# A change to a kernel

A Trainium2 kernel in raw Bass. Each change is traced through the code before it is run; then its result is given, and at the end why.

## The inputs

From the reference program:

~~~python
kernel_name = 'mk_adaln_d2_jaxref_r8_0ae4ef'
~~~

The reference program's inputs, by name, type and shape:

~~~text
L0_attn_x: float32 [4, 1024, 128]
L0_attn_Wxproj: float32 [96, 128]
L0_attn_Wdt: float32 [1, 64]
L0_attn_bdt: float32 [1]
L0_attn_Wxs: float32 [16, 128]
L0_attn_A_log: float32 [1, 16]
L0_attn_Wout: float32 [128, 16]
L0_attn_Dp: float32 [128]
L0_ffn_Wg: float32 [16, 128]
L0_ffn_W1: float32 [16, 128, 128]
L0_ffn_b1: float32 [16, 128]
L0_ffn_W2: float32 [16, 128, 128]
L0_ffn_b2: float32 [16, 128]
L0_ffn_W3: float32 [16, 128, 128]
L0_ffn_b3: float32 [16, 128]
L0_c: float32 [4, 128]
L0_wmod: float32 [128, 768]
L1_attn_Wq: float32 [128, 128]
L1_attn_Wk: float32 [128, 128]
L1_attn_Wv: float32 [128, 128]
L1_attn_Wo: float32 [128, 128]
L1_attn_rel_emb: float32 [32, 16]
L1_ffn_ln1_w: float32 [128]
L1_ffn_ln1_b: float32 [128]
L1_ffn_q_w: float32 [128, 128]
L1_ffn_q_b: float32 [128]
L1_ffn_k_w: float32 [128, 128]
L1_ffn_k_b: float32 [128]
L1_ffn_v_w: float32 [128, 128]
L1_ffn_v_b: float32 [128]
L1_ffn_o_w: float32 [128, 128]
L1_ffn_o_b: float32 [128]
L1_ffn_ln2_w: float32 [128]
L1_ffn_ln2_b: float32 [128]
L1_ffn_router_w: float32 [128, 16]
L1_ffn_fc1_w: float32 [16, 128, 512]
L1_ffn_fc1_b: float32 [16, 512]
L1_ffn_fc2_w: float32 [16, 512, 128]
L1_ffn_fc2_b: float32 [16, 128]
L1_c: float32 [4, 128]
L1_wmod: float32 [128, 768]
~~~

## The kernel

This version passes the check below. Parts that the changes do not touch are left out, as marked.

~~~python
from contextlib import ExitStack
import concourse.bass as bass
from concourse import mybir
F32 = mybir.dt.float32
BF16 = mybir.dt.bfloat16
I32 = mybir.dt.int32
ALU = mybir.AluOpType
ACT = mybir.ActivationFunctionType
AX = mybir.AxisListType
P = 128
B, L, D = 4, 1024, 128
TOK = B * L
NT = TOK // P
TB = L // P
CH = 512
# ... lines 16 to 19 left out
SP = 32
E = 16
H, HD = 16, 8
HG = 4
NG = H // HG
VA = HD + 1
# ... lines 26 to 32 left out
C_ID, C_TRI, C_MA, C_MB = 0, 128, 256, 384
# ... lines 34 to 40 left out
        self.eng, self.sem, self.at, self.base = eng, sem, 0, 0
# ... lines 42 to 49 left out
def load_and_modulate(nc, k, m):
    with ExitStack() as c:
# ... lines 52 to 63 left out
        chain = nc.alloc_semaphore("mod_chain")
# ... lines 65 to 119 left out
def measure(nc, k, src, tiles):
    for t in tiles:
        ins = nc.vector.bn_stats(k.stats[:, t, :], src[:, t, :])
    return ins
# ... lines 124 to 137 left out
def normalise(nc, k, tag, src, dst, scale_of, shift_of, loads, measured=0):
    QT = CH // P
    SLOTS = 4
    with ExitStack() as c:
        def sb(name, shape, dt=F32):
            return c.enter_context(nc.sbuf_tensor(tag + name, shape, dt))
        mean, var, rstd, dif, shift = (sb(n, [P, NT]) for n in ("mean", "var", "rstd", "dif", "shift"))
        xn = sb("xn", [P, SLOTS, QT, D])
        var_ready, sd_ready, chain, rstd_ready, dve_xn, pool_xn, turned, kept = (
            nc.alloc_semaphore(tag + n) for n in ("var_r", "sd", "chain", "rstd", "dve_xn", "pool_xn", "turned", "kept"))
# ... lines 148 to 194 left out
def scan_sublayer(nc, k, m):
    with ExitStack() as c:
        def sb(name, shape, dt=F32):
            return c.enter_context(nc.sbuf_tensor("ss_" + name, shape, dt))
# ... lines 199 to 207 left out
        loaded, dtw, dtw_kept, proj, chain, act_done, y_ready, aready = (
            nc.alloc_semaphore("ss_" + n) for n in
# ... lines 210 to 220 left out
        with nc.Block() as block:
            @block.tensor
            def _(pe):
# ... lines 224 to 236 left out
                for t in range(NT):
                    b, bank = t // TB, t // 4
# ... lines 239 to 300 left out
def first_mixture(nc, k, m, by_distance):
    GR, PER, TOPG, TOPK, ROUTE = 4, E // 4, 2, 4, 2.5
    with ExitStack() as c:
        def sb(name, shape, dt=F32):
            return c.enter_context(nc.sbuf_tensor("gm_" + name, shape, dt))
# ... lines 306 to 320 left out
        (gate_in, loaded, logits, sig, chain, w_ready, w_turned, wT_ready, b2_done, y_begun, up, silu, prod, down,
         added, gated_step) = (
            nc.alloc_semaphore("gm_" + n) for n in
# ... lines 324 to 526 left out
def attention_inputs(nc, m, a, c):
    def sb(name, shape):
        return c.enter_context(nc.sbuf_tensor(a.tag + name, shape, F32))
    a.w, a.bias, a.vb = sb("w", [P, 3, D]), sb("bias", [P, 2]), sb("vb", [P, D])
    a.w_in = nc.alloc_semaphore(a.tag + "w_in")
    a.loads = [nc.alloc_semaphore(a.tag + f"loads{g}") for g in range(NG)]
    def loads(sp):
        sp.dma_start(a.w[:], m[a.tag + "w"]).then_inc(a.w_in, 16)
        sp.dma_start(a.bias[:], m[a.tag + "bias"]).then_inc(a.w_in, 16)
        sp.dma_start(a.vb[:], m[a.tag + "vb"].broadcast_to([P, D])).then_inc(a.w_in, 16)
        if a.causal:
            sp.dma_start(a.ob[:].rearrange("p b d -> p (b d)"), m["ca_ob"].broadcast_to([P, D])).then_inc(a.w_in, 16)
    return loads
def projection(nc, k, a):
# ... lines 541 to 548 left out
    stored = [nc.alloc_semaphore(tag + f"stored{s}") for s in range(2)]
    part1, rest1, part2, rest2 = (
        [nc.alloc_semaphore(tag + f"{n}{o}") for o in "qk"] for n in ("part1_", "rest1_", "part2_", "rest2_"))
# ... lines 552 to 554 left out
    def sync(sp):
        for b in range(B):
            for n in range(3):
                for o in range(2):
                    sp.wait_ge((part1, part2, rest2)[n][o], PER * (b + 1))
                    sp.dma_start(a.qk[o, :, n if o else 2 - n, :, b * L:(b + 1) * L],
                                 parts[:, b % 2, o, n, :]).then_inc(stored[b % 2], 16)
            if b == 1:
                sp.wait_ge(stored[0], 6 * 16)
                load_operands(sp, k, a, 0, 0)
        for s in range(2):
            sp.wait_ge(stored[s], B // 2 * 6 * 16)
# ... lines 567 to 585 left out
    def scalar(act):
        act.wait_ge(halved, 2)
        for i in range(NCH + 1):
            for o in range(2):
                if i < NCH:
                    act.wait_ge(done, 2 * i + o + 1)
                    if i >= 2 * PER:
                        act.wait_ge(stored[i // PER % 2], i // (2 * PER) * 6 * 16)
# ... lines 594 to 599 left out
        for s in range(2):
            act.wait_ge(stored[s], B // 2 * 6 * 16)
# ... lines 602 to 611 left out
    def vector(dve):
        dve.wait_ge(loaded, (4 if a.causal else 3) * 16)
        nc.vector.tensor_scalar(w[:, 0, :], w[:, 0, :], HD ** -0.5, None, ALU.mult).then_inc(halved, 1)
        nc.vector.tensor_scalar(bias[:, 0:1], bias[:, 0:1], HD ** -0.5, None, ALU.mult).then_inc(halved, 1)
        nc.vector.memset(a.v[:, :, :, HD:VA], 1.0).then_inc(ones_set, 1)
# ... lines 617 to 633 left out
ROWS = 6 * HD
NLOAD = 12 * 16
def load_operands(sp, k, a, b, g):
    for base in range(2):
        for o in range(2):
            row = 64 * base
            for n in (3, 2, 1):
                start = a.qk[o, g * HG + base, 3 - n if o == 0 else 0, :, bass.ds(b * L, L)]
                rows = bass.AP(start.tensor, start.offset, [[TOK, n * HD], [2 * 3 * HD * TOK, 2], [1, L]])
                slot = (k.qop, k.kop)[o][row:row + n * HD, g, :, :]
                sp.dma_start(slot, rows).then_inc(a.loads[g], 16)
                row += n * HD
def attend(nc, k, m, a):
    causal, tag = a.causal, a.tag + "at_"
    RING = 16
    RP = RING // HG
    LAG = 2
# ... lines 651 to 654 left out
    NU = B * NG
    NPAIR = HG // 2
    HB = CH // P
# ... lines 658 to 662 left out
        for half in range(2):
# ... lines 664 to 670 left out
    PIECES = pieces()
    NP_ = len(PIECES)
    NB_ = NP_ * HG
    NQ_ = NP_ * NPAIR
    half_of = [half for half, segs in PIECES]
    last_of = {half: max(n for n in range(NP_) if half_of[n] == half) for half in range(2)}
# ... lines 677 to 685 left out
        half, segs = PIECES[n]
# ... lines 687 to 729 left out
    ITEMS = turn_list()
    turned_at = {(u, half): x for x, (u, half, t) in enumerate(ITEMS) if t is None}
    reduced_by = {(u, half): max(x for x, it in enumerate(ITEMS) if it[:2] == (u, half) and it[2]) for u in range(NU) for half in range(2)}
    def plan():
# ... lines 734 to 745 left out
        for u, half, t in ITEMS:
# ... lines 747 to 768 left out
        for s in range(NU * NQ_):
            u, n, pair = s // NQ_, s % NQ_ // NPAIR, s % NPAIR
# ... lines 771 to 776 left out
            if pair == 0 and n in (LAG, last_of[0] + 1 + LAG):
                act += 0.59
            for _ in range(2):
                act = max(act, pe + 0.2) + 0.117 + width(n) * 0.000835
                exped.append(act)
            vn = (n - LAG) % NP_
            values = value_cost(vn, pair)
            due = exped[e + 3 - NBANK] + 0.1 if e + 3 >= NBANK else pe
            while x < len(ITEMS) and ITEMS[x][0] <= u + 1:
                cost = top_cost(ITEMS[x][2])
                ready = read[x - 2] + 0.1
                if ITEMS[x][2] is None:
                    ready = max(ready, read[reduced_by[ITEMS[x][:2]]] + 0.35)
                late = now[s] - due_at[x]
                if (late < LATE or not s // NQ_) and (ready > pe + 0.05 or late < 0 and pe + cost[0] + values > due):
                    break
                put(s)
            pe += values
# ... lines 795 to 803 stand in the diff
        def sem(name):
            return nc.alloc_semaphore(tag + name)
        qop, kop, loads, m_wo = k.qop, k.kop, a.loads, m[a.tag + "wo"]
        top = sb("top", [P, 2, 2, 2, NPAIR, HB])
        negm = sb("negm", [HG * HB, 2, P], BF16)
        ring = a.ring = sb("ring", [P, RING, CH])
        a.low = sb("low", [P, 2 * 3 * TB * HG * 32])
# ... lines 811 to 825 stand in the diff
                                "pv_done", "o_copied", "vs_zero", "vs_ready"))
        A_BANK, B_BANK, O_BANK = 0, 4, 7
        JOINS = 1 if causal else 2
        FLIPS = 0 if causal else H * NEAR // CH
        flipped, near_kept = sem("flipped"), sem("near_kept")
        if FLIPS:
            near_flat = a.near[:].rearrange("p h q -> p (h q)")
        def where(u):
            return u // NG, u % NG
        def slot_of(x):
            return A_BANK + 2 * (x % 2)
        def bank_of(u, t):
            return (u * NB_ + t) % NBANK
        def ring_of(u, n):
            return (u * NP_ + n) % RP
        first = projection(nc, k, a)
        with nc.Block() as block:
            @block.sync
            def _(sp):
                first.sync(sp)
                def largest(u, half):
                    b, g = where(u)
                    sp.wait_ge(a_read, turned_at[u, half] + 1)
                    for pair in range(NPAIR):
                        for base in range(2):
                            row, at = 64 * base + ROWS, (base * NPAIR + pair) * HB
                            sp.dma_start(qop[row:row + 1, g, pair, half * CH:(half + 1) * CH],
                                         negm[at:at + HB, half, :]).then_inc(mrow[g][half], 16)
                def store(u, half):
                    b, g = where(u)
                    sp.wait_ge(o_copied, 2 * u + half + 1)
                    for j in range(HG):
                        sp.dma_start(a.o[b, g * HG + j, :, half * CH:(half + 1) * CH],
                                     osb[32 * j:32 * j + VA, half * CH:(half + 1) * CH]).then_inc(stored[half], 16)
                def load(u):
# ... lines 861 to 892 stand in the diff
                    u, n = s // NQ_, s % NQ_ // NPAIR
                    if s % NQ_ == 0 and u + 2 < NU:
                        load(u + 2)
# ... lines 896 to 912 stand in the diff
                first.tensor(pe)
                def top_turn(x):
                    u, half, t = ITEMS[x]
                    b, g = where(u)
                    slot = slot_of(x)
                    if t is None:
                        if x >= 2:
                            pe.wait_ge(a_read, max(x - 1, reduced_by[u, half] + 1))
                        if half == 1 or not causal:
                            pe.wait_ge(joined, u * JOINS + half * (JOINS - 1) + 1)
                        nc.tensor.transpose(k.ps[0:HG * HB, slot, 0:P], top[:, 0, half, :, :, :].rearrange("p s r i -> p (s r i)"),
                                            k.cst[:, C_ID:C_ID + P]).then_inc(a_filled, 1)
                        return
                    if half == 0:
                        pe.wait_ge(loads[g], (b + 1) * NLOAD)
                    if x >= 2:
                        pe.wait_ge(a_read, x - 1)
                    pair, i, k0, k1 = t
                    diag = causal and k0 <= i * P < k1
                    for s in range(2):
                        rows = slice(64 * s, 64 * s + ROWS)
                        ins = nc.tensor.matmul(k.ps[:, slot + s, 0:k1 - k0], qop[rows, g, pair, i * P:(i + 1) * P],
# ... lines 935 to 937 left out
                    ins.then_inc(a_filled, 1)
                def add_mask(slot, at):
                    for part in range(2):
                        for s in range(2):
                            rows = slice(64 * s, 64 * s + 64)
# ... lines 943 to 945 left out
                def score_pair(u, n, pair):
# ... lines 947 to 949 left out
                    if n == first_of[half] and pair == 0:
                        pe.wait_ge(mrow[g][half], (b + 1) * HG * 16)
                    if u * NB_ + t + 1 >= NBANK:
                        pe.wait_ge(exped, u * NB_ + t + 2 - NBANK)
                    for i, q0, q1, at in segs:
                        for s in range(2):
                            rows = slice(64 * s, 64 * s + ROWS + 1)
# ... lines 957 to 960 left out
                def value_turn(u, n, part):
                    half = half_of[n]
                    parts = value_parts(n)
                    if part == 0:
                        if n == 0:
                            pe.wait_ge(vs_ready, u + 1)
                        if n == first_of[half] and (u or half):
                            pe.wait_ge(o_copied, 2 * u + half)
                        pe.wait_ge(exped, u * NB_ + (n + 1) * HG)
                        if n in NEARS:
                            pe.wait_ge(scaled, u * len(NEARS) + NEARS.index(n) + 1)
                    for x, (var, i, s0, s1, at) in enumerate(parts[part]):
                        for j in range(HG):
                            ins = nc.tensor.matmul(k.ps[32 * j:32 * j + 32, O_BANK, s0 - half * CH:s1 - half * CH],
                                                   vs[:, u % 2, var, i, j, :], ring[:, ring_of(u, n) * HG + j, at:at + s1 - s0],
                                                   start=(n == first_of[half] and part == 0 and x == 0),
                                                   stop=(n == last_of[half] and x == len(parts[part]) - 1 and (part == 1 or not parts[1])),
                                                   skip_group_check=True)
                    if part == 1 or not parts[1]:
                        ins.then_inc(pv_done, 1)
                def flip(f):
                    if f >= NBANK:
# ... lines 983 to 997 stand in the diff
                        flip(x // 2)
                if FLIPS:
                    pe.wait_ge(near_kept, FLIPS)
                for u in range(NU):
                    for n in range(NP_):
                        owner, vn = (u, n - LAG) if n >= LAG else (u - 1, NP_ - LAG + n)
                        for pair in range(NPAIR):
# ... lines 1005 to 1028 stand in the diff
                            pb, pg = where(u - 1)
                            dve.wait_ge(mrow[pg][half], (pb + 1) * HG * 16)
                        nc.vector.tensor_scalar(negm[:, half, :], k.ps[0:HG * HB, slot, 0:P], -1.0, None, ALU.mult).then_inc(a_read, 1)
                        continue
                    pair, i, k0, k1 = t
                    nc.vector.tensor_reduce(top[:, k0 // CH, half, :, pair, i % HB], k.ps[:, slot:slot + 2, 0:k1 - k0],
                                            AX.X, ALU.max).then_inc(a_read, 1)
                    if x == reduced_by[u, half] and (half == 1 or not causal):
                        dve.wait_ge(a_read, x + 1)
# ... lines 1038 to 1077 stand in the diff
                for f in range(FLIPS):
                    act.wait_ge(flipped, f + 1)
                    nc.scalar.copy(near_flat[:, f * CH:(f + 1) * CH], k.ps[:, B_BANK + f % NBANK, :]).then_inc(near_kept, 1)
                def copy_out(u, half):
                    if u:
                        act.wait_ge(stored[half], u * HG * 16)
                    act.wait_ge(pv_done, u * NP_ + last_of[half] + 1)
                    nc.scalar.copy(osb[:, half * CH:(half + 1) * CH], k.ps[:, O_BANK, :]).then_inc(o_copied, 1)
                for u in range(NU):
                    for t in range(NB_):
                        n = t // HG
                        if t == LAG * HG and u:
                            copy_out(u - 1, 1)
                        if t == (last_of[0] + 1 + LAG) * HG:
                            copy_out(u, 0)
                        if t % 2 == 0:
                            act.wait_ge(b_filled, u * NQ_ + t // 2 + 1)
                        if t % HG == 0 and u * NP_ + n >= RP:
                            act.wait_ge(pv_done, u * NP_ + n + 1 - RP)
                        nc.scalar.activation(ring[:, ring_of(u, n) * HG + t % HG, 0:width(n)],
                                             k.ps[:, B_BANK + bank_of(u, t), 0:width(n)], ACT.Exp).then_inc(exped, 1)
                copy_out(NU - 1, 1)
            @block.gpsimd
            def _(pool):
# ... lines 1102 to 1111 left out
                def next_values(u):
                    if u == NU - 1:
                        return
                    if u:
                        pool.wait_ge(pv_done, u * NP_)
                    values(u + 1)
                def select(u, n):
                    pool.wait_ge(exped, u * NB_ + (n + 1) * HG)
                    pool.sem_inc(piece_in, 1)
                    s = ring_of(u, n) * HG
                    for i, q0, q1, at in PIECES[n][1]:
                        if q0 == i * P:
                            w = ring[:, s:s + HG, at:at + P]
                            ins = nc.gpsimd.affine_select(w, w, [[0, HG], [1, P]], ALU.is_ge, 0.0, base=0,
                                                          channel_multiplier=-1)
                    ins.then_inc(scaled, 1)
                def weigh(u, n):
                    i, q0, q1, at = PIECES[n][1][0]
                    lo, hi = near(n)
                    for j in range(HG):
                        pool.wait_ge(exped, u * NB_ + n * HG + j + 1)
                        w = ring[:, ring_of(u, n) * HG + j, lo - q0:hi - q0]
                        ins = nc.gpsimd.tensor_tensor(w, w, a.near[:, u % NG * HG + j, lo - (i - 1) * P:hi - (i - 1) * P], ALU.mult)
                    ins.then_inc(scaled, 1)
# ... lines 1136 to 1141 stand in the diff
                    for n in NEARS:
                        if n == NEARS[len(NEARS) // 2]:
                            next_values(u)
                        if causal:
# ... lines 1146 to 1153 stand in the diff
            return c.enter_context(nc.sbuf_tensor("rb_" + name, shape, F32))
        self.nc, self.k = nc, k
        self.near, self.left, self.right = sb("near", [P, H, NEAR]), sb("left", [P, H]), sb("right", [P, H])
        self.rel, self.top, self.strip = sb("rel", [NBK, H]), sb("top", [H, 1]), sb("strip", [H, STRIP])
        self.rel_in, self.picked, self.top_ready, self.strip_ready, self.strip_out, self.spread = (
            nc.alloc_semaphore("rb_" + n) for n in ("rel_in", "picked", "top", "strip_r", "strip_out", "spread"))
    def load(self, sp, m):
        sp.dma_start(self.rel[:], m["rel_emb"]).then_inc(self.rel_in, 16)
    def spread_out(self, sp):
        dram = self.k.strip_dram
        sp.wait_ge(self.strip_ready, 1)
        sp.dma_start(dram, self.strip[:]).then_inc(self.strip_out, 16)
        sp.wait_ge(self.strip_out, 16)
        sp.dma_start(self.near[:], bass.AP(dram.tensor, 0, [[1, P], [STRIP, H], [1, NEAR]])).then_inc(self.spread, 16)
        sp.dma_start(self.left[:], bass.AP(dram.tensor, STRIP - 1, [[0, P], [STRIP, H]]),
                     allow_slow_non_contiguous=True).then_inc(self.spread, 16)
        sp.dma_start(self.right[:], bass.AP(dram.tensor, 0, [[0, P], [STRIP, H]]),
                     allow_slow_non_contiguous=True).then_inc(self.spread, 16)
        sp.wait_ge(self.spread, 48)
    def pick(self, pe, bank):
        pe.wait_ge(self.rel_in, 16)
        self.nc.tensor.matmul(self.k.ps[0:H, bank, :], self.rel[:], self.k.cst[0:NBK, C_OH:C_OH + STRIP],
                              start=True, stop=True).then_inc(self.picked, 1)
    def largest(self, dve, bank):
        dve.wait_ge(self.picked, 1)
        self.nc.vector.tensor_reduce(self.top[:], self.k.ps[0:H, bank, :], AX.X, ALU.max, negate=True).then_inc(self.top_ready, 1)
    def exps(self, act, bank):
        act.wait_ge(self.top_ready, 1)
        self.nc.scalar.activation(self.strip[:], self.k.ps[0:H, bank, :], ACT.Exp, bias=self.top[:]).then_inc(self.strip_ready, 1)
def biased_attention(nc, k, m, by_distance):
    a = Core()
    a.tag, a.causal = "ba_", False
# ... lines 1186 to 1191 left out
            def sb(name, shape, dt=F32):
                return c.enter_context(nc.sbuf_tensor("ba_" + name, shape, dt))
# ... lines 1194 to 1197 left out
def modulate(nc, k, tag, src, dst, row_scale, row_shift, loads):
    with ExitStack() as c:
        def sb(name, shape, dt=F32):
            return c.enter_context(nc.sbuf_tensor(tag + name, shape, dt))
        mean, var, rstd, dif, shift = (sb(n, [P, NT]) for n in ("mean", "var", "rstd", "dif", "shift"))
        var_ready, sd_ready, chain, rstd_ready, dve_plain, scaled, last_scaled = (
            nc.alloc_semaphore(tag + n) for n in ("var_r", "sd", "chain", "rstd", "dve_plain", "scaled", "last_scaled"))
# ... lines 1205 to 1208 left out
        with nc.Block() as block:
            block.sync(loads)
            @block.vector
            def _(dve):
# ... lines 1213 to 1215 left out
                for b in range(B - 1):
# ... lines 1217 to 1219 left out
                    dve.wait_ge(dve_plain, (b + 1) * TB // 2)
# ... lines 1221 to 1240 left out
def route(nc, k, m, r):
    with ExitStack() as c:
        def sb(name, shape, dt=F32):
            return c.enter_context(nc.sbuf_tensor("ro_" + name, shape, dt))
        wr, trash, ids = r.wr, r.trash, r.ids
        mean, var, rstd, dif, shift = (sb(n, [P, NT]) for n in ("mean", "var", "rstd", "dif", "shift"))
        var_ready, sd_ready, rstd_ready, dve_plain, act_plain = (
            nc.alloc_semaphore("ro_" + n) for n in ("var_r", "sd", "rstd", "dve_plain", "act_plain"))
# ... lines 1249 to 1259 left out
        logits, e_ready, chain, ch_ready, counts, turned, moved = (
            nc.alloc_semaphore("ro_" + n) for n in
            ("logits", "e_ready", "chain", "ch_ready", "counts", "turned", "moved"))
        ex_go, to_ready, ids_set, copied, gated_h = (
            nc.alloc_semaphore("ro_" + n) for n in ("ex_go", "to_ready", "ids_set", "copied", "gated_h"))
# ... lines 1265 to 1270 left out
        with nc.Block() as block:
            block.sync(r.loads)
            @block.tensor
            def _(pe):
                def turn(i):
# ... lines 1276 to 1281 left out
                    ins.then_inc(turned, 1)
# ... lines 1283 to 1298 left out
            def _(act):
# ... lines 1300 to 1302 left out
                for i in range(NCH + 1):
# ... lines 1304 to 1307 left out
                    if i:
                        act.wait_ge(turned, i)
# ... lines 1310 to 1319 left out
            def _(pool):
                pool.wait_ge(loaded, 48)
                for i in range(2):
                    nc.gpsimd.tensor_copy(r.xt[:, i, :, D:D + 1].bitcast(I32), ids[:, i, :].unsqueeze(2)).then_inc(ids_set, 1)
# ... lines 1324 to 1332 left out
            def _(dve):
# ... lines 1334 to 1393 left out
                for b in range(B):
                    h = r.hidden[:, b * TB:(b + 1) * TB, :]
                    xs = k.x[:, b * TB:(b + 1) * TB, :]
                    vec.tensor_tensor(h, h, k.row[:, 2, b:b + 1, :].broadcast_to([P, TB, D]), ALU.mult).then_inc(gated_h, 1)
# ... lines 1398 to 1401 left out
        nc.gpsimd.indirect_dma_start(k.rows_in, bass.IndirectOffsetOnAxis(ap=r.to[:, i, t:t + 1], axis=0),
                                     r.xt[:, i, t, :], None).then_inc(r.sent, 16)
# ... lines 1404 to 1407 left out
def experts(nc, k, m, r):
    QT, FB = CAP // P, FF // P
    with ExitStack() as c:
        def sb(name, shape, dt=F32):
            return c.enter_context(nc.sbuf_tensor("ex_" + name, shape, dt))
        fc1, fc2, b1, b2 = r.fc1, r.fc2, r.b1, r.b2
        xi = sb("xi", [P, 2, QT, D + 1])
        to = sb("to", [P, E, QT, 1], I32)
# ... lines 1416 to 1418 left out
        back = k.qop[:].rearrange("p g a n -> p (g a n)").bitcast(F32).rearrange("p (i n j d) -> p i n j d", i=2, n=4, j=4)
        consts_in = r.consts_in
        turned, xT_ready, up, act_done, down, eo_ready = (
            nc.alloc_semaphore("ex_" + n) for n in
# ... lines 1423 to 1426 left out
        first, both, gated, summed, ids_kept, x_stored = (
            nc.alloc_semaphore("ex_" + n) for n in ("first", "both", "gated", "summed", "ids_kept", "x_stored"))
        with nc.Block() as block:
            @block.gpsimd
            def _(pool):
# ... lines 1432 to 1436 left out
                for n in range(NCH):
# ... lines 1438 to 1440 left out
                    nc.gpsimd.tensor_tensor(y, y, k.row[:, 2, b:b + 1, :].broadcast_to([P, 4, D]), ALU.mult).then_inc(gated, 1)
            @block.sync
            def _(sp):
                def rows(e, s):
                    sp.dma_start(xi[:, s, :, :], k.rows_in[bass.ds(e * CAP, CAP), :].rearrange("(q p) d -> p q d", p=P)).then_inc(x_in[s], 16)
# ... lines 1446 to 1467 left out
                for n in range(NCH):
                    if n >= 4:
                        sp.wait_ge(summed, n - 3)
# ... lines 1471 to 1474 left out
                for n in range(NCH):
                    sp.wait_ge(summed, n + 1)
# ... lines 1477 to 1479 left out
            def _(pe):
                def turn(e, s, n):
# ... lines 1482 to 1486 left out
                    ins.then_inc(turned, 1)
# ... lines 1488 to 1545 left out
            def _(dve):
                dve.wait_ge(consts_in, 32)
                def turned_in(e, s, n):
                    dve.wait_ge(turned, e + 1)
# ... lines 1550 to 1552 left out
                    nc.vector.tensor_copy(to[:, bass.ds(e, 1), :, :].rearrange("p a q b -> p (a q) b"), xi[:, s, :, D:D + 1].bitcast(I32)).then_inc(ids_kept, 1)
# ... lines 1554 to 1561 left out
                def pair(i):
# ... lines 1563 to 1566 left out
                def add(n):
# ... lines 1568 to 1570 left out
                    nc.vector.tensor_tensor(xs, xs, back[:, 1, n % 4, :, :], ALU.add).then_inc(summed, 1)
# ... lines 1572 to 1591 left out
    a.tag, a.causal = "ca_", True
    r = Core()
    with ExitStack() as c:
        def sb(name, shape, dt=F32):
            return c.enter_context(nc.sbuf_tensor("cs_" + name, shape, dt))
# ... lines 1597 to 1599 left out
        a.ob = sb("ob", [P, 1, D])
# ... lines 1601 to 1619 left out
        r.to = sb("to", [P, 2, NT], I32)
# ... lines 1621 to 1641 left out
        def sb(name, shape, dt=F32):
            return c.enter_context(nc.sbuf_tensor(name, shape, dt))
        k = Core()
        k.ps = c.enter_context(nc.psum_tensor("ps", [P, 8, CH], F32))
        k.x = sb("x_tok", [P, NT, D])
        k.hT = sb("hT", [P, TOK])
        k.cst = sb("cst", [P, C_W])
# ... lines 1649 to 1652 left out
        k.qop = sb("qop", [P, NG, 2, L], BF16)
        k.kop = sb("kop", [P, NG, 2, L], BF16)
        k.half = sb("half", [P, 2, 2, P], BF16)
# ... lines 1656 to 1671 left out
def constants():
# ... lines 1673 to 1680 left out
    half = a[:, C_HALF:C_W].reshape(P, 2, 2, P)
    for part in range(2):
        for base in range(2):
            rows = slice(64 * part, 64 * part + 64)
# ... lines 1685 to 1756 left out
~~~

## The check

Each version is built for the chip and then run in the instruction-level simulator with its race detector on. The run must end, and the outputs must be finite and agree with the reference within bounds. A version can fail by a data race, a semaphore race, a deadlock, NaN or inf, wrong values, a read of memory that it has not written, or a refusal by the build. The simulator fills memory that was never written with NaN and refuses most reads of bytes that still belong to an earlier tile.

## Change 1, to the kernel above

~~~diff
--- before.py
+++ after.py
@@ -795,9 +795,22 @@
         return steps, before_first
     STEPS, BEFORE_FIRST = plan()
     last_step = max(s for s in range(len(STEPS)) if STEPS[s])
-    JOIN_STEPS = [last_step + 4, last_step + 8, last_step + 13]
-    OUT_STEP = min(s for s in range(len(STEPS)) for x in STEPS[s] if ITEMS[x][0] == NU - 1) + 4
-    first_of_last = min(x for x in range(len(ITEMS)) if ITEMS[x][0] == NU - 1)
+    LAST = (NU - 1) * NQ_
+    FETCH_STEP = (NU - 3) * NQ_ + (LAG + 2) * NPAIR
+    LAST_FETCH = max(last_step + 1, LAST + LAG * NPAIR)
+    if causal:
+        INVERT_AT = {min(x for s in range(FETCH_STEP + 5 + 5 * b, len(STEPS)) for x in STEPS[s]): b for b in range(B - 1)}
+        OUT_STEP, SPREAD_STEP = FETCH_STEP + 20, FETCH_STEP + 22
+        LATE_AT = {LAST + 1: ("join", 0, 0), LAST + 3: ("join", 0, 1), LAST + 5: ("join", 1, 0), LAST + 7: ("join", 1, 1),
+                   LAST + 9: ("join", 2, 0), LAST + 11: ("join", 2, 1), LAST + 13: ("turn", 3, 0), LAST + 16: ("back", 3, 0),
+                   LAST + 19: ("join", 3, 0)}
+    else:
+        INVERT_AT = {}
+        LATE_AT = {LAST + 17: ("join", 0, 0), LAST + 19: ("join", 0, 1), LAST + 21: ("join", 1, 0), LAST + 23: ("turn", 3, 0),
+                   LAST + 25: ("join", 1, 1), LAST + 26: ("back", 3, 0), LAST + 28: ("join", 2, 0), LAST + 30: ("join", 2, 1),
+                   LAST + 31: ("join", 3, 0)}
+    LATE_TURNS = [LATE_AT[s] for s in sorted(LATE_AT)] + [("turn", 3, 1), ("back", 3, 1), ("join", 3, 1)]
+    place = {turn: y for y, turn in enumerate(LATE_TURNS)}
     with ExitStack() as c:
         def sb(name, shape, dt=F32):
             return c.enter_context(nc.sbuf_tensor(tag + name, shape, dt))
@@ -811,15 +824,21 @@
         vs = a.low[:, 0:2 * NV * TB * HG * 32].rearrange("p (s v t h d) -> p s v t h d", s=2, v=NV, t=TB, h=HG)
         spare = qop[:, 0, :, :].rearrange("p r n -> p (r n)").bitcast(F32)
         wo = spare[:, 0:B * D].rearrange("p (b d) -> p b d", b=B)
-        few = spare[:, B * D:B * D + (B - 1) * P].rearrange("p (b q) -> p b q", b=B - 1)
+        few = spare[:, B * D:B * D + B * P].rearrange("p (b q) -> p b q", b=B)
         num = k.hT[:].rearrange("p (b q) -> p b q", b=B)
-        den = [num[:, B - 1, :]] + [qop[:, g, :, :].rearrange("p r n -> p (r n)").bitcast(F32) for g in (1, 2, 1)]
+        if causal:
+            den = [a.low[:, 2 * TB * HG * 32 + b * L:2 * TB * HG * 32 + (b + 1) * L] for b in range(B)]
+        else:
+            den = [num[:, B - 1, :]] + [qop[:, g, :, :].rearrange("p r n -> p (r n)").bitcast(F32) for g in (1, 2, 1)]
+        KEPT = (NG - 1) * HG * HD
+        inv = sb("inv", [P, HB * HG])
+        turned = sb("turned", [P, HB * HG, HD])
         osb = sb("osb", [P, L])
         mrow = [[sem(f"mrow{g}_{half}") for half in range(2)] for g in range(NG)]
         stored = [sem(f"stored{half}") for half in range(2)]
-        few_in, few_out, inverted, piece_in, wo_in, wo_ready, num_ready, summed, ob_added = (
-            sem(n) for n in ("few_in", "few_out", "inverted", "piece_in", "wo_in", "wo_ready", "num_ready", "summed", "ob_added"))
-        num_in, den_in = ([sem(f"{n}{b}") for b in range(B)] for n in ("num_in", "den_in"))
+        few_out, inverted, piece_in, wo_in, wo_ready, num_ready, late_filled, late_read, inv_ready, ob_added = (
+            sem(n) for n in ("few_out", "inverted", "piece_in", "wo_in", "wo_ready", "num_ready", "late_filled", "late_read", "inv_ready", "ob_added"))
+        few_in, num_in, den_in = ([sem(f"{n}{b}") for b in range(B)] for n in ("few_in", "num_in", "den_in"))
         (a_filled, a_read, joined, b_filled, exped, scaled, pv_done, o_copied,
          vs_zero, vs_ready) = (sem(n) for n in
                                ("a_filled", "a_read", "joined", "b_filled", "exped", "scaled",
@@ -861,32 +880,43 @@
                     if u >= 3:
                         sp.wait_ge(pv_done, (u - 2) * NP_ - LAG)
                     load_operands(sp, k, a, *where(u))
+                def held(b):
+                    return KEPT if b == B - 1 else P
                 def sums_in(b):
-                    sp.dma_start(few[:, b % (B - 1), :], weight_sums(a, b)).then_inc(few_in, 16)
-                    sp.dma_start(num[:, b, :], bass.AP(a.o.tensor, b * H * VA * L, [[VA * L, H], [L, HD], [1, L]])).then_inc(num_in[b], 16)
+                    sp.dma_start(few[0:held(b), b, :], weight_sums(a, b, held(b))).then_inc(few_in[b], 16)
+                def num_load(b):
+                    n = held(b)
+                    sp.dma_start(num[0:n, b, :], bass.AP(a.o.tensor, b * H * VA * L, [[VA * L, n // HD], [L, HD], [1, L]])).then_inc(num_in[b], 16)
                 def sums_out(b):
-                    sp.dma_start(weight_sums(a, b), few[:, b % (B - 1), :]).then_inc(few_out, 16)
+                    sp.dma_start(weight_sums(a, b, held(b)), few[0:held(b), b, :]).then_inc(few_out, 16)
                 def spread(b):
-                    sp.wait_ge(few_out, (b + 1 if b == B - 1 else B - 1) * 16)
-                    sp.dma_start(den[b], bass.AP(a.o.tensor, b * H * VA * L + HD * L, [[VA * L, H], [0, HD], [1, L]])).then_inc(den_in[b], 16)
+                    n = held(b)
+                    sp.dma_start(den[b][0:n, :], bass.AP(a.o.tensor, b * H * VA * L + HD * L,
+                                                         [[VA * L, n // HD], [0, HD], [1, L]])).then_inc(den_in[b], 16)
                 def early_sums(s):
-                    if s == (NU - 3) * NQ_ + (LAG + 2) * NPAIR:
+                    if s == FETCH_STEP:
                         sp.wait_ge(pv_done, (NU - 3) * NP_)
                         for half in range(2):
                             sp.wait_ge(stored[half], (NU - 3) * HG * 16)
                         sp.dma_start(wo, m_wo.unsqueeze(1).broadcast_to([P, B, D])).then_inc(wo_in, 16)
                         for b in range(B - 1):
                             sums_in(b)
-                    if s == OUT_STEP:
-                        sp.wait_ge(inverted, 1)
+                        for b in range(B - 1):
+                            num_load(b)
+                    if causal and s == OUT_STEP:
+                        sp.wait_ge(inverted, B - 1)
                         for b in range(B - 1):
                             sums_out(b)
-                        spread(0)
-                        sp.wait_ge(pv_done, (NU - 2) * NP_)
-                        spread(1)
-                    if s == (NU - 1) * NQ_ + (LAG + 1) * NPAIR:
-                        sp.wait_ge(pv_done, (NU - 1) * NP_)
-                        spread(2)
+                    if causal and s == SPREAD_STEP:
+                        sp.wait_ge(few_out, (B - 1) * 16)
+                        for b in range(B - 1):
+                            spread(b)
+                    if s == LAST_FETCH:
+                        for half in range(2):
+                            sp.wait_ge(stored[half], (NU - 1) * HG * 16)
+                        sums_in(B - 1)
+                        if causal:
+                            num_load(B - 1)
                 load(1)
                 largest(0, 0)
                 for s in range(NU * NQ_ + (LAG + 1) * NPAIR):
@@ -896,17 +926,22 @@
                     for x in (STEPS[s] if s < len(STEPS) else ()):
                         if ITEMS[x][2] is None:
                             largest(*ITEMS[x][:2])
-                    if s % NPAIR == 0 and n == LAG and u:
+                    if s % NPAIR == 0 and n == LAG and 0 < u < NU:
                         store(u - 1, 1)
-                    if s % NPAIR == 0 and n == last_of[0] + 1 + LAG:
+                    if s % NPAIR == 0 and n == last_of[0] + 1 + LAG and u < NU - 1:
                         store(u, 0)
                     early_sums(s)
-                for half in range(2):
-                    sp.wait_ge(stored[half], NU * HG * 16)
-                sp.wait_ge(num_ready, B - 1)
-                sums_in(B - 1)
-                sp.wait_ge(inverted, 2)
-                sums_out(B - 1)
+                sp.wait_ge(inverted, B)
+                for b in range(B - 1 if causal else 0, B):
+                    sums_out(b)
+                sp.wait_ge(few_out, B * 16)
+                if not causal:
+                    sp.wait_ge(pv_done, (NU - 1) * NP_)
+                    for b in range(B - 1):
+                        spread(b)
+                    sp.wait_ge(num_ready, 1)
+                    num_load(B - 1)
+                    sp.wait_ge(num_ready, 2)
                 spread(B - 1)
             @block.tensor
             def _(pe):
@@ -983,15 +1018,33 @@
                         pe.wait_ge(near_kept, f - NBANK + 1)
                     nc.tensor.matmul(k.ps[:, B_BANK + f % NBANK, :], k.cst[:, C_FLIP:C_FLIP + P],
                                      near_flat[:, f * CH:(f + 1) * CH], start=True, stop=True).then_inc(flipped, 1)
-                def join_turn(b):
-                    x = len(ITEMS) + b
-                    pe.wait_ge(num_ready, b + 1)
-                    pe.wait_ge(*((wo_in, 16) if a.causal else (wo_ready, 1)))
-                    pe.wait_ge(a_read, x - 1)
-                    for t in range(TB):
-                        ins = nc.tensor.matmul(k.ps[:, slot_of(x) + t // 4, (t % 4) * P:(t % 4 + 1) * P], num[:, b, t * P:(t + 1) * P],
-                                               wo[:, b, :], start=True, stop=True)
-                    ins.then_inc(a_filled, 1)
+                def late_turn(kind, b, half):
+                    y = place[kind, b, half]
+                    if y == 0:
+                        pe.wait_ge(a_read, len(ITEMS))
+                    elif y >= 4:
+                        pe.wait_ge(late_read, y - 3)
+                    if kind == "turn":
+                        pe.wait_ge(o_copied, 2 * (NU - 1) + half + 1)
+                    elif kind == "back":
+                        pe.wait_ge(late_read, place["turn", b, half] + 1)
+                    else:
+                        pe.wait_ge(num_ready, b + 1)
+                        if b == B - 1:
+                            pe.wait_ge(late_read, place["back", b, half] + 1)
+                        pe.wait_ge(*((wo_in, 16) if causal else (wo_ready, 1)))
+                    for t in range(HB):
+                        q = half * HB + t
+                        out = k.ps[:, A_BANK + y % 4, t * P:(t + 1) * P]
+                        if kind == "turn":
+                            ins = nc.tensor.transpose(out, osb[:, q * P:(q + 1) * P], k.cst[:, C_ID:C_ID + P])
+                        elif kind == "back":
+                            ins = nc.tensor.matmul(k.ps[KEPT:P, A_BANK + y % 4, t * P:(t + 1) * P],
+                                                   turned[:, t * HG:(t + 1) * HG, :].rearrange("p j d -> p (j d)"),
+                                                   k.cst[:, C_ID:C_ID + P], start=True, stop=True)
+                        else:
+                            ins = nc.tensor.matmul(out, num[:, b, q * P:(q + 1) * P], wo[:, b, :], start=True, stop=True)
+                    ins.then_inc(late_filled, 1)
                 for x in range(BEFORE_FIRST):
                     top_turn(x)
                     if x % 2 and x // 2 < FLIPS:
@@ -1005,24 +1058,28 @@
                             score_pair(u, n, pair)
                             for x in STEPS[u * NQ_ + n * NPAIR + pair]:
                                 top_turn(x)
-                            if u * NQ_ + n * NPAIR + pair in JOIN_STEPS:
-                                join_turn(JOIN_STEPS.index(u * NQ_ + n * NPAIR + pair))
+                            if u * NQ_ + n * NPAIR + pair in LATE_AT:
+                                late_turn(*LATE_AT[u * NQ_ + n * NPAIR + pair])
                             if owner >= 0 and value_parts(vn)[pair]:
                                 value_turn(owner, vn, pair)
                 for n in range(NP_ - LAG, NP_):
                     for part in range(2):
                         if value_parts(n)[part]:
                             value_turn(NU - 1, n, part)
-                join_turn(B - 1)
+                for turn in LATE_TURNS[len(LATE_AT):]:
+                    late_turn(*turn)
             @block.vector
             def _(dve):
+                def invert(b):
+                    rows = few[0:KEPT if b == B - 1 else P, b, :]
+                    dve.wait_ge(few_in[b], 16)
+                    nc.vector.reciprocal(rows, rows).then_inc(inverted, 1)
                 first.vector(dve)
                 for x, (u, half, t) in enumerate(ITEMS):
                     b, g = where(u)
                     slot = slot_of(x)
-                    if x == first_of_last:
-                        dve.wait_ge(few_in, (B - 1) * 16)
-                        nc.vector.reciprocal(few, few).then_inc(inverted, 1)
+                    if x in INVERT_AT:
+                        invert(INVERT_AT[x])
                     dve.wait_ge(a_filled, x + 1)
                     if t is None:
                         if u:
@@ -1038,40 +1095,82 @@
                         nc.vector.tensor_tensor(top[:, 0, half, :, :, :], top[:, 0, half, :, :, :], top[:, 1, half, :, :, :],
                                                 ALU.max).then_inc(joined, 1)
                 def weigh_sums(b):
+                    rows = slice(0, KEPT if b == B - 1 else P)
                     dve.wait_ge(num_in[b], 16)
                     dve.wait_ge(den_in[b], 16)
-                    nc.vector.tensor_tensor(num[:, b, :], num[:, b, :], den[b], ALU.mult).then_inc(num_ready, 1)
-                def add_rows(b):
-                    x = len(ITEMS) + b
-                    rows = a.dst[:, b * TB:(b + 1) * TB, :]
-                    dve.wait_ge(a_filled, x + 1)
-                    if a.causal:
-                        dve.wait_ge(ob_added, b + 1)
-                    nc.vector.tensor_tensor(rows, rows, k.ps[:, slot_of(x):slot_of(x) + 2, :].rearrange("p s (t d) -> p (s t) d", d=D),
-                                            ALU.add).then_inc(a_read, 1)
-                    dve.wait_ge(a_read, x + 1)
-                    measure(nc, k, a.dst, range(b * TB, (b + 1) * TB))
-                def add_bias(b):
-                    if a.causal:
-                        rows = a.dst[:, b * TB:(b + 1) * TB, :]
-                        nc.vector.tensor_tensor(rows, rows, a.ob[:].broadcast_to([P, TB, D]), ALU.add).then_inc(ob_added, 1)
+                    nc.vector.tensor_tensor(num[rows, b, :], num[rows, b, :], den[b][rows, :], ALU.mult).then_inc(num_ready, 1)
+                def filled(y):
+                    dve.wait_ge(late_filled, y + 1)
+                    return k.ps[:, A_BANK + y % 4, :]
+                def add_rows(b, half):
+                    y = place["join", b, half]
+                    bank = filled(y)
+                    if causal:
+                        dve.wait_ge(ob_added, B)
+                    rows = a.dst[:, b * TB + half * HB:b * TB + (half + 1) * HB, :]
+                    nc.vector.tensor_tensor(rows, rows, bank.rearrange("p (t d) -> p t d", d=D), ALU.add).then_inc(late_read, 1)
+                def measure_rows(b, half):
+                    dve.wait_ge(late_read, place["join", b, half] + 1)
+                    measure(nc, k, a.dst, range(b * TB + half * HB, b * TB + (half + 1) * HB))
+                def scale_turned(half):
+                    bank = filled(place["turn", B - 1, half]).rearrange("p (n d) -> p n d", d=32)
+                    nc.vector.reciprocal(inv[:], bank[:, :, HD]).then_inc(inv_ready, 1)
+                    dve.wait_ge(inv_ready, half + 1)
+                    nc.vector.tensor_tensor(turned[:], bank[:, :, 0:HD], inv[:].unsqueeze(2).broadcast_to([P, HB * HG, HD]),
+                                            ALU.mult).then_inc(late_read, 1)
+                def keep_back(half):
+                    y = place["back", B - 1, half]
+                    filled(y)
+                    nc.vector.tensor_copy(num[KEPT:P, B - 1, half * CH:(half + 1) * CH], k.ps[KEPT:P, A_BANK + y % 4, :]).then_inc(late_read, 1)
                 dve.wait_ge(wo_in, 16)
-                if not a.causal:
+                if causal:
+                    weigh_sums(0)
+                    weigh_sums(1)
+                    weigh_sums(2)
+                    add_rows(0, 0)
+                    add_rows(0, 1)
+                    add_rows(1, 0)
+                    invert(3)
+                    add_rows(1, 1)
+                    measure_rows(0, 0)
+                    measure_rows(0, 1)
+                    add_rows(2, 0)
+                    add_rows(2, 1)
+                    scale_turned(0)
+                    measure_rows(1, 0)
+                    measure_rows(1, 1)
+                    keep_back(0)
+                    weigh_sums(3)
+                    measure_rows(2, 0)
+                    measure_rows(2, 1)
+                else:
+                    for b in range(B):
+                        invert(b)
                     nc.vector.tensor_tensor(wo, wo, k.row[:, 1, :, :], ALU.mult).then_inc(wo_ready, 1)
-                weigh_sums(0)
-                add_bias(0)
-                weigh_sums(1)
-                add_bias(1)
-                add_rows(0)
-                weigh_sums(2)
-                add_bias(2)
-                add_bias(3)
-                add_rows(1)
-                add_rows(2)
-                dve.wait_ge(few_in, B * 16)
-                nc.vector.reciprocal(few[:, 0, :], few[:, 0, :]).then_inc(inverted, 1)
-                weigh_sums(3)
-                add_rows(3)
+                    weigh_sums(0)
+                    weigh_sums(1)
+                    weigh_sums(2)
+                    add_rows(0, 0)
+                    add_rows(0, 1)
+                    add_rows(1, 0)
+                    scale_turned(0)
+                    add_rows(1, 1)
+                    measure_rows(0, 0)
+                    measure_rows(0, 1)
+                    keep_back(0)
+                    measure_rows(1, 0)
+                    measure_rows(1, 1)
+                    weigh_sums(3)
+                    add_rows(2, 0)
+                    add_rows(2, 1)
+                    measure_rows(2, 0)
+                    measure_rows(2, 1)
+                add_rows(3, 0)
+                scale_turned(1)
+                measure_rows(3, 0)
+                keep_back(1)
+                add_rows(3, 1)
+                measure_rows(3, 1)
             @block.scalar
             def _(act):
                 first.scalar(act)
@@ -1136,6 +1235,10 @@
                 nc.gpsimd.memset(vs, 0.0).then_inc(vs_zero, 1)
                 pool.wait_ge(vs_zero, 1)
                 values(0)
+                if causal:
+                    for b in range(B):
+                        rows = a.dst[:, b * TB:(b + 1) * TB, :]
+                        nc.gpsimd.tensor_tensor(rows, rows, a.ob[:].broadcast_to([P, TB, D]), ALU.add).then_inc(ob_added, 1)
                 if FLIPS:
                     pool.wait_ge(near_kept, FLIPS)
                 for u in range(NU):
@@ -1146,8 +1249,8 @@
                             select(u, n)
                         else:
                             weigh(u, n)
-def weight_sums(a, b):
-    return bass.AP(a.o.tensor, b * H * VA * L + HD * L, [[VA * L, H], [P, L // P], [1, P]])
+def weight_sums(a, b, rows):
+    return bass.AP(a.o.tensor, b * H * VA * L + HD * L, [[VA * L, rows // TB], [P, L // P], [1, P]])
 class BiasByDistance:
     def __init__(self, nc, k, c):
         def sb(name, shape):
~~~

### Trace

1. Hunks in order.
 - Plan constants: `JOIN_STEPS` and `first_of_last` go; `LAST`, `FETCH_STEP`, `LAST_FETCH`, `INVERT_AT`, `LATE_AT`, `LATE_TURNS` and `place` come.
 - Buffers: `few` gets B slots, causal `den` moves to `a.low`, `inv` and `turned` are new; `few_in` becomes one semaphore per b; `late_filled`, `late_read`, `inv_ready` are new.
 - Sync: `held`, `num_load`, partial rows for b=3, new fetch, out and spread places; the stores of unit 15 go.
 - Tensor: `late_turn` of kinds join, turn and back on banks 0..3.
 - Vector: `invert`, half-batch `add_rows`, `scale_turned`, `keep_back`, new order.
 - Pool: adds `a.ob` to `a.dst`. `weight_sums` takes `rows`.

2. Sizes. `spare` is `qop[:, 0]`, 2·1024 BF16 = 1024 F32. `wo` takes 0..511 and `few` 512..1023, an exact fit. `a.low` has 2·3·8·4·32 = 6144 columns. Causal `den` starts at 2048, and 2048+4·1024 = 6144, also exact. `vs` takes 2·NV·1024 columns; the NV line is left out, and NV=1 for causal would end it at 2048. The `den` base is written as just that size. `inv` and `turned` add 64+512 bytes per partition.

3. Is `spare` free at the fetch? NU=16. Group 0 is last used by unit 12. The sync queue waits `pv_done, (NU-3)*NP_`, all values of units 0..12. Both `stored` waits ask 13·64 = 832. `store(12,1)` was issued at n=2 of unit 13, and the fetch is at n=4, so the count is reachable. Batches 0..2 are units 0..11, so the early `num_load` reads landed data. `num` is `k.hT`, whose projection reads precede those values.

4. Row splits. `KEPT` = 3·4·8 = 96. `weight_sums(a,3,96)` is [12,8,128], 96 rows of 128. `num_load(3)` is [12,8,1024] into rows 0:96. The remaining heads 12..15 are exactly unit 15, which is never stored. `LAST_FETCH` waits `stored` at 15·64 = 960; `store(14,1)` is issued at LAST+4, before `early_sums` of that same step, and `LAST_FETCH` is no earlier. This closes.

5. Kept heads. `osb` has rows 32j+d. The transpose gives columns 32j+d per query; with `d=32` the view is 16 groups, and `bank[:, :, HD]` is the sum. `turned` is [P,16,8]. Each back matmul has 32 weight columns and writes partitions 96..127, so its output starts on a quadrant. Row 96+8j+d is head 12+j, dimension d, matching `num`. The padding rows of `osb` come from the 32-wide value matmuls over a zeroed `vs`, so they are finite. `keep_back` reads and writes from partition 96 on both sides, 4-byte data.

6. Could `start=True` four times in one bank damage results? The Trainium skill says the flag clears bits, not data, and nothing here accumulates across those column blocks. Closed.

7. Bank reuse. y=0 waits `a_read, len(ITEMS)`, so banks 0..3 are all read. y≥4 waits `late_read, y-3`. This needs the Vector order to equal the y order. Causal y: 00,01,10,11,20,21,turn,back,30,turn,back,31. Vector: add 00,01,10,11,20,21, `scale_turned(0)`, `keep_back(0)`, add 30, `scale_turned(1)`, `keep_back(1)`, add 31. Equal. Non-causal y: 00,01,10,turn,11,back,20,21,30,turn,back,31; the Vector list reads the same. Score banks 4..6 and O bank 7 stay apart.

8. `turned` and `inv` reuse. `scale_turned(1)` first waits `late_filled, 10`, which follows the first back turn (y=7 causal, y=5 otherwise) on PE. The skill states that matmuls complete in program order, so the old `turned` has been read. RAW on `inv` is closed by `dve.wait_ge(inv_ready, half + 1)`, and RAW on `a.dst` by `measure_rows` waiting `late_read`.

9. Join of b=3. PE waits `num_ready` 4 for rows 0:96 and `late_read, place["back",...]+1` for rows 96:128. `weigh_sums(3)` touches only rows 0:96. Both writers are covered.

10. Non-causal `den[0]` is `num[:, 3, :]`. `spread(0)` writes all of it, `weigh_sums(0)` reads it, then `wait_ge(num_ready, 1)` precedes `num_load(3)`. PE waits `num_ready` 1 before its first late turn and `keep_back(0)` waits `late_filled` on Vector, so that read is complete, and `weigh_sums(0)` had waited `den_in[0]`. `den[3]` shares group 1 with `den[1]`; `wait_ge(num_ready, 2)` precedes `spread(3)`. Groups 1 and 2 are free after `pv_done, 15*NP_`, units 13 and 14 included.

11. Can PE block a cycle, causal? The segments suggest 10 pieces, so NQ_=20, LAST=300, FETCH 268, OUT 288, SPREAD 290. At 301 PE waits all items read and `num_ready` 1. The needed spread follows inversions 0..2, hung on items from steps 273, 278 and 283 on. All items are read at step 301 only if the plan finishes by then; `plan` is partly left out. The old `last_step + 13`, having to be a step below 320, bounds `last_step` at 306 under that piece count. Items may run a unit ahead (`ITEMS[x][0] <= u + 1`), which makes an end by 301 plausible but not proven. This stays the open risk.

12. `invert(3)` sits before `add_rows(1,1)`. It needs `few_in[3]`, hence `copy_out(14,1)`, hence values of unit 14, done at LAST+3. PE runs through y=4,5,6 needing only `late_read` 1,2,3, so no cycle. At LAST+19, PE waits `weigh_sums(3)`; the sync queue then has no wait on a later PE step, since unit 15 is never stored. `turn` at LAST+13 needs `copy_out(15,0)`, at piece 5, whose values are issued by LAST+9.

13. Non-causal: 16 pieces, NQ_=32. Join 00 at LAST+17 waits `inverted` 4 through the sync queue; `few_in[3]` needs only unit 14. Sync passes its remaining steps without unit 15 stores. `turn` at LAST+23 needs values of piece 7, issued by LAST+19. LAST+31 is the last step, so every entry is met.

14. Semaphore sharing. `few_out` is waited at 48 with three DMAs issued and at 64 with four, always the full total. Each `few_in`, `num_in` and `den_in` has one DMA. `inverted` has one producer.

15. Pool bias. Is `a.ob` landed? It counts on `w_in`; the Pool lines before `values(0)` are left out. `vector` of the projection waits all 64 before it sets the ones of `a.v`, which `values` presumably reads, so the order is transitive if Pool waits for `a.v`. Vector waits `ob_added, B` before touching `a.dst`, and the four row ranges are disjoint.

16. Weighing. Buffers, banks, counts and both Vector orders close. What remains open is the fixed step LAST+1 against the hidden plan, the Pool wait, and the total semaphore count. The riskiest new access is PE reading `num[:, 3]` composed from two writers, closed by `pe.wait_ge(late_read, place["back", b, half] + 1)` together with `num_ready`. The forecast is a pass, with deadlock as the leading alternative.

Verdict before the run: it passes the check (chance of passing: 75 in 100).

### Result

The version passed the check. It also gave the right result on a Trainium2 chip.

## Why change 1 passed

A near version failed with a semaphore race:

~~~text
SemaphoreRace: SP (I-3188) increments semaphore 184:ba_at_few_in from 48 to 64 and is not ordered after DVE (I-10973)'s wait for it >= 48, which can be met by SP (I-3135) (incremented it to 16), SP (I-3136) (incremented it to 32), SP (I-3137) (incremented it to 48) and also by SP (I-3136) (incremented it to 32), SP (I-3137) (incremented it to 48) and this update: on hardware the wait may pass after either.
~~~

From that version to this one:

~~~diff
--- before.py
+++ after.py
@@ -837,7 +837,7 @@
         mrow = [[sem(f"mrow{g}_{half}") for half in range(2)] for g in range(NG)]
         stored = [sem(f"stored{half}") for half in range(2)]
-        few_in, few_out, inverted, piece_in, wo_in, wo_ready, num_ready, late_filled, late_read, inv_ready, ob_added = (
-            sem(n) for n in ("few_in", "few_out", "inverted", "piece_in", "wo_in", "wo_ready", "num_ready", "late_filled", "late_read", "inv_ready", "ob_added"))
-        num_in, den_in = ([sem(f"{n}{b}") for b in range(B)] for n in ("num_in", "den_in"))
+        few_out, inverted, piece_in, wo_in, wo_ready, num_ready, late_filled, late_read, inv_ready, ob_added = (
+            sem(n) for n in ("few_out", "inverted", "piece_in", "wo_in", "wo_ready", "num_ready", "late_filled", "late_read", "inv_ready", "ob_added"))
+        few_in, num_in, den_in = ([sem(f"{n}{b}") for b in range(B)] for n in ("few_in", "num_in", "den_in"))
         (a_filled, a_read, joined, b_filled, exped, scaled, pv_done, o_copied,
          vs_zero, vs_ready) = (sem(n) for n in
@@ -884,5 +884,5 @@
                     return KEPT if b == B - 1 else P
                 def sums_in(b):
-                    sp.dma_start(few[0:held(b), b, :], weight_sums(a, b, held(b))).then_inc(few_in, 16)
+                    sp.dma_start(few[0:held(b), b, :], weight_sums(a, b, held(b))).then_inc(few_in[b], 16)
                 def num_load(b):
                     n = held(b)
@@ -1073,5 +1073,5 @@
                 def invert(b):
                     rows = few[0:KEPT if b == B - 1 else P, b, :]
-                    dve.wait_ge(few_in, (max(b, B - 2) + 1) * 16)
+                    dve.wait_ge(few_in[b], 16)
                     nc.vector.reciprocal(rows, rows).then_inc(inverted, 1)
                 first.vector(dve)
@@ -1251,5 +1251,5 @@
                             weigh(u, n)
 def weight_sums(a, b, rows):
-    return bass.AP(a.o.tensor, b * H * VA * L + HD * L, [[VA * L, rows // HD], [P, L // P], [1, P]])
+    return bass.AP(a.o.tensor, b * H * VA * L + HD * L, [[VA * L, rows // TB], [P, L // P], [1, P]])
 class BiasByDistance:
     def __init__(self, nc, k, c):
~~~

The easiest place to break was `few_in` in the non-causal block. Its `invert(b)` calls run after the items, while SP issues `sums_in(B - 1)` at `LAST_FETCH`. SP's `inverted` wait before that point is under `causal and s == OUT_STEP`, so here SP waits for `inverted` only after the loop.

In the near version all four sums shared one semaphore, and `(max(b, B - 2) + 1) * 16` made the first wait 48. The message names `ba_at_few_in`: the fourth DMA's increment, 48 to 64, is not ordered after that wait, nor after I-3135's increment, which the wait counts. The wait can therefore be met without I-3135's increment, and `invert(0)` could read `few` rows still in flight. That the fourth is the `sums_in(B - 1)` DMA is likely, since the message gives only ids.

The deciding rule is in the message. The DMA page of the Trainium skill gives the ground: a DMA's 16 arrives as separate engine completions, so when DMAs in flight share a semaphore, a wait for less than their full total can pass before an earlier one has landed. `.then_inc(few_in[b], 16)` with `dve.wait_ge(few_in[b], 16)` gives each wait exactly one DMA that can meet it. The `rows // HD` to `rows // TB` edit is inert, since both are 8.

The trace in hindsight. Step 14 decided it: "Each `few_in`, `num_in` and `den_in` has one DMA" closes the real risk, though it does not notice that the non-causal block lacks the `inverted` wait before the fourth fetch. Step 12 is false in "needing only `late_read` 1,2,3": the joins y=4 and y=5 also wait `num_ready` 3, and the turn y=6 waits `o_copied` 31. Those waits are met, so no cycle follows. Step 11 guessed the causal piece count and left `last_step` open; the pass settles that no deadlock arises at LAST+1. Step 15 rested on left-out Pool lines; the simulator found no race there. The semaphore total left open in step 16 was accepted by the build.

To carry over. When a change moves DMAs onto a shared semaphore across phases, check in every variant of the kernel whether a later DMA can be issued when neither the consumer's earlier wait is known to have passed nor the DMAs it counts are known to have completed; if it can be, give each DMA its own semaphore.
